# A change to a kernel

A Trainium2 kernel in raw Bass. Each change is traced through the code before it is run; then its result is given, and at the end why.

## The inputs

From the reference program:

~~~python
kernel_name = 'mk_prb_d1_jaxref_r4_9857e3'
_drawn_inputs = setup_inputs
def setup_inputs(seed: int=0):
    np.random.seed(seed)
    _w = jnp.asarray
    def _L0_attn_setup():
        import jax, jax.numpy as jnp
        import numpy as np
        import math
        DIM, NHEAD, WINDOW = (256, 16, 128)
        DK = DIM // NHEAD
        key = jax.random.key(seed)
        k1, k2, k3 = jax.random.split(key, 3)
        x = jax.random.normal(k1, (4, 512, DIM), dtype=jnp.float32)
        w_qkv = jax.random.normal(k2, (3 * DIM, DIM), dtype=jnp.float32) * (1.0 / math.sqrt(DIM))
        w_proj = jax.random.normal(k3, (DIM, DIM), dtype=jnp.float32) * (1.0 / math.sqrt(DIM))
        return {'x': x, 'w_qkv': w_qkv, 'w_proj': w_proj}
    _L0_attn_in = _L0_attn_setup()
    def _L0_ffn_setup():
        import jax, jax.numpy as jnp
        import numpy as np
        B, S, H, I, E, K = (2, 128, 256, 128, 64, 8)
        key = jax.random.key(seed)
        ks = jax.random.split(key, 8)
        return {'hidden_states': jax.random.normal(ks[0], (B, S, H), dtype=jnp.float32), 'router_w': jax.random.normal(ks[1], (H, E), dtype=jnp.float32) * 0.02, 'shared_gate_w': jax.random.normal(ks[2], (H, I), dtype=jnp.float32) * 0.02, 'shared_up_w': jax.random.normal(ks[3], (H, I), dtype=jnp.float32) * 0.02, 'shared_down_w': jax.random.normal(ks[4], (I, H), dtype=jnp.float32) * 0.02, 'expert_gate_k': jax.random.normal(ks[5], (E, H, I), dtype=jnp.float32) * 0.02, 'expert_up_k': jax.random.normal(ks[6], (E, H, I), dtype=jnp.float32) * 0.02, 'expert_down_k': jax.random.normal(ks[7], (E, I, H), dtype=jnp.float32) * 0.02}
    _L0_ffn_in = _L0_ffn_setup()
    _d = {'L0_attn_x': _L0_attn_in['x'], 'L0_attn_w_qkv': _L0_attn_in['w_qkv'], 'L0_attn_w_proj': _L0_attn_in['w_proj'], 'L0_ffn_router_w': _L0_ffn_in['router_w'], 'L0_ffn_shared_gate_w': _L0_ffn_in['shared_gate_w'], 'L0_ffn_shared_up_w': _L0_ffn_in['shared_up_w'], 'L0_ffn_shared_down_w': _L0_ffn_in['shared_down_w'], 'L0_ffn_expert_gate_k': _L0_ffn_in['expert_gate_k'], 'L0_ffn_expert_up_k': _L0_ffn_in['expert_up_k'], 'L0_ffn_expert_down_k': _L0_ffn_in['expert_down_k']}
    _x0 = _d['L0_attn_x']
    _d['L0_attn_x'] = jax.random.normal(jax.random.fold_in(jax.random.key(seed), 1), (4, 1024, 256), dtype=_x0.dtype)
    del _x0
    return _d
def setup_inputs(seed=0):
    import zlib
    import numpy as np
    out = dict(_drawn_inputs(seed))
    spreads = {}
    factors = {'L0_ffn_router_w': 8.0,
     'L0_ffn_shared_gate_w': 4.846,
     'L0_ffn_shared_up_w': 4.784,
     'L0_ffn_shared_down_w': 4.809,
     'L0_ffn_expert_gate_k': 8.0,
     'L0_ffn_expert_up_k': 8.0,
     'L0_ffn_expert_down_k': 8.0}
    for name, (base, spread) in spreads.items():
        noise = np.random.default_rng([zlib.crc32(name.encode()), seed]).standard_normal(out[name].shape)
        drawn = base * np.exp(spread * noise) if base else spread * noise
        out[name] = jnp.asarray(drawn.astype(out[name].dtype))
    for name, factor in factors.items():
        out[name] = (out[name] * factor).astype(out[name].dtype)
    return out
~~~

## The kernel

This version passes the check below. Parts that the changes do not touch are left out, as marked.

~~~python
from contextlib import ExitStack
from itertools import count
import numpy as np
import concourse.bass as bass
from concourse import mybir
F32 = mybir.dt.float32
BF16 = mybir.dt.bfloat16
I32 = mybir.dt.int32
ALU = mybir.AluOpType
ACT = mybir.ActivationFunctionType
AX = mybir.AxisListType
P = 128
B, T, D = 4, 1024, 256
NTOK = B * T
NTILE = NTOK // P
NH, DK = 16, 16
TT = T // P
NE, K, I = 64, 8, 128
# ... lines 19 to 21 left out
CH = 512
# ... lines 23 to 26 left out
KS = 6 * DK
KM = KS + 2
NU = B * NH
HG = 4
NG = NU // HG
# ... lines 32 to 36 left out
NACC = 4
XR = 16
WR = 8
MB = 3
E_F, AT_F, LOAD_F, SRC_F = range(4)
NFIELD = 4
NEW_BIT, PLACE_BIT = 7, 8
class Chain:
    def __init__(self, engine, semaphore, base=0):
        self.engine, self.semaphore, self.base, self.n = engine, semaphore, base, 0
    def done(self, instruction):
        instruction.then_inc(self.semaphore, 1)
        self.n += 1
    def wait(self):
        self.engine.wait_ge(self.semaphore, self.base + self.n)
def project(nc, ctx, x, w_qk, w_vr, c_f32, c_ids, keep):
    qk_d, rows_d, slots_d, meta_d, acc_d = keep["dram"]
    ident, cb, v_sb, meta, idx8, zeros, banks, fill_done = keep["sbuf"]
    before, ones_b = cb[:, P:2 * P], cb[:, 2 * P:3 * P]
    def sb(name, shape, dt=F32):
        return ctx.enter_context(nc.sbuf_tensor(name, shape, dt))
    def sem(name):
        return ctx.enter_context(nc.semaphore(name))
# ... lines 60 to 100 left out
    with nc.Block() as block:
        @block.sync
        def _(sp):
            def load(c, j):
                sp.dma_start(xin[:, j, :, :], x[bass.ds(c * TPC, TPC), :, :].rearrange("n p c -> p n c")
                             ).then_inc(x_in[j], 16)
# ... lines 107 to 114 left out
            def step(c, b, j, last):
# ... lines 116 to 118 left out
                for o in range(4):
                    sp.wait_ge(lo_ready, c * 4 + o + 3)
                    dst = qk_d[:, bass.ds(b * D + (o % 2) * P, P), o // 2, j * CH:(j + 1) * CH
                               ].rearrange("s p t -> p s t")
                    for first, n, part in SLOTS[o // 2]:
                        src = parts[:, j, o, part:part + 1, :].to_broadcast([P, n, CH]) if o < 2 else \
                            parts[:, j, o, part:part + n, :]
                        sp.dma_start(dst[:, first:first + n, :], src).then_inc(parts_out[j], 16)
# ... lines 127 to 135 left out
        def _(act):
            def copy_xT(c, j):
                act.wait_ge(turned, c + 2)
                nc.scalar.copy(xT[:, j, :, :], keep["psum"][:, 0:2, :]).then_inc(xT_ready, 1)
            def step(c, b, j, last):
# ... lines 141 to 148 left out
                for o in range(5):
# ... lines 150 to 153 left out
                    if o > 0:
                        act.wait_ge(rest_ready, c * 4 + o + 2)
                        nc.scalar.copy(parts[:, j, o - 1, 1, :], rest[:, (o - 1) % 2, :]).then_inc(mid_ready, 1)
# ... lines 157 to 188 left out
        def _(dve):
# ... lines 190 to 222 left out
            def normalise(c, b, j):
                dve.wait_ge(dve_a, c * VN + VN)
                dve.wait_ge(xn_copied, c + 1)
                if not (isinstance(c, int) and c == 0):
                    dve.wait_ge(turned, c)
                for t in range(TPC):
                    done = nc.vector.tensor_scalar(xn[:, j, t, :], xin[:, j, t, :], small[:, 5, t:t + 1],
                                                   small[:, 9, t:t + 1], ALU.subtract, ALU.mult)
                done.then_inc(xn_ready, 1)
# ... lines 232 to 260 left out
            def count(c):
# ... lines 262 to 266 left out
                nc.vector.tensor_tensor(base[:, bass.ds(c + 1, 1), :], base[:, bass.ds(c, 1), :],
                                        banks[7][:, 0:NE].unsqueeze(1), ALU.add).then_inc(dve_c, 1)
# ... lines 269 to 288 left out
            nc.vector.tensor_copy(ident[:, :], consts[:, 0:P]).then_inc(consts_ready, 1)
# ... lines 290 to 300 left out
        def _(pe):
# ... lines 302 to 308 left out
            def count(c):
# ... lines 310 to 313 left out
                nc.tensor.matmul(banks[6][:, 0:TPC * NE], before, tiles(TPC), start=True, stop=False,
                                 skip_group_check=True)
# ... lines 316 to 349 left out
def end_routing(nc, dve, chain, keep, last_ready, slots_ready, meta_ready):
    consts, chosen, base, slot, blk, blk_i, junk, top8, cols, meta_c = keep["routing"]
    idx8, blk_table = keep["sbuf"][4], keep["fill"][1]
# ... lines 353 to 371 left out
    chain.done(nc.vector.tensor_tensor(mine, mine, starts.unsqueeze(1).to_broadcast([P, NTILE, NE]), ALU.add))
# ... lines 373 to 375 left out
    for n in range(NTILE):
# ... lines 377 to 379 left out
    for c in range(MB):
        for f, of, col in ((0, one, c), (1, some, c), (2, some, MB + c)):
            chain.done(nc.vector.scalar_tensor_tensor(
                junk[:, :], ends, consts[:, 6 * P + col:6 * P + col + 1], of, ALU.is_le, ALU.mult,
                accum_out=cols[:, f, c:c + 1]))
# ... lines 385 to 408 left out
    chain.done(nc.vector.tensor_tensor(meta_c[:, LOAD_F, :], cols[:, 3, :], cols[:, 5, :], ALU.add))
    chain.wait()
    dve.sem_inc(meta_ready, 1)
def attend(nc, ctx, keep, onorm, x, w_proj, res, wp, m_in):
    qk_d, rows_d, slots_d, meta_d, acc_d = keep["dram"]
    ident, cb, v_sb, meta, idx8, zeros, banks, fill_done = keep["sbuf"]
    template, blk_table = keep["fill"]
    ident_b, mask_prev, mask_next = (cb[:, k * P:(k + 1) * P] for k in (0, 3, 4))
    def sb(name, shape, dt=F32):
        return ctx.enter_context(nc.sbuf_tensor(name, shape, dt))
    def sem(name):
        return ctx.enter_context(nc.semaphore(name))
# ... lines 421 to 445 stand in the diff
    s2_ready, p_ready, pv_done, o_read = sem("s2_ready"), sem("p_ready"), sem("pv_done"), sem("o_read")
    rows_in, scattered = sems("rows_in", RR), sems("scattered", RR)
    dve_tick, mask_ready, dve_r = sem("dve_tick"), sem("mask_ready"), sem("dve_r")
    last_ready, slots_ready, meta_ready, meta_out, meta_in = (
        sem("last_ready"), sem("slots_ready"), sem("meta_ready"), sem("meta_out"), sem("meta_in"))
# ... lines 451 to 504 stand in the diff
            sp.wait_ge(meta_in, 16)
        @block.tensor
        def _(pe):
            def masks(bank, i, n):
                if i > 0:
                    last = nc.tensor.matmul(banks[bank][:, 0:P], ident_b, mask_prev, start=False,
                                            stop=(i == TT - 1), skip_group_check=True)
                if i < TT - 1:
# ... lines 513 to 618 stand in the diff
            nc.vector.memset(va[:, :, :, DK:DK + 1], 1.0).then_inc(va_const, 1)
            nc.vector.tensor_copy(mask_q[:, 0:P], mask_prev).then_inc(mask_ready, 1)
# ... lines 621 to 688 stand in the diff
                last_regs, any_regs = ([pool.alloc_register(f"{name}{8 * i + k}") for k in range(8)]
                                       for name in ("last_block", "any_block"))
                pool.load(last_regs, blk_table[0:1, 0, 8 * i:8 * i + 8])
                pool.load(any_regs, blk_table[0:1, 1, 8 * i:8 * i + 8])
                for k in range(8):
                    at = bass.RuntimeValue.of_register_unchecked(last_regs[k], min_val=0, max_val=NB_ROUTED - 1)
                    some = bass.RuntimeValue.of_register_unchecked(any_regs[k], min_val=0, max_val=1)
                    pool.dma_start(slots_d[bass.ds(at * P, P), :], template[:, :], cond=some).then_inc(filled, 16)
            def load(i, j):
                if not is_first(i) or j >= RR:
                    pool.wait_ge(scattered[j % RR], i * (16 * K) + (16 * K) * (j // RR))
                    pool.sem_inc(pool_tick, 1)
                pool.dma_start(row_ring[:, j % RR, :], rows_d[bass.ds(i * (RR * P) + j * P, P), :]
                               ).then_inc(rows_in[j % RR], 16)
            def scatter(i, j):
                pool.wait_ge(rows_in[j], i * 16 + 16)
                pool.sem_inc(pool_tick, 1)
                nc.gpsimd.tensor_copy(idx_ring[:, j, :].unsqueeze(1), idx8[:, bass.ds(i * RR + j, 1), :]
                                      ).then_inc(idx_ready, 1)
                pool.wait_ge(idx_ready, i * RR + (j + 1))
                pool.sem_inc(pool_tick, 1)
                for k in range(K):
                    nc.gpsimd.indirect_dma_start(
                        out=slots_d, out_offset=bass.IndirectOffsetOnAxis(ap=idx_ring[:, j, k:k + 1], axis=0),
                        in_=row_ring[:, j, :], in_offset=None).then_inc(scattered[j], 16)
            def step(i, last):
                for j in range(RR):
# ... lines 716 to 722 stand in the diff
            for i in range(NE // 8):
                fill(i)
            pool.wait_ge(slots_ready, 1)
            pool.wait_ge(fill_done, 16)
            pool.wait_ge(filled, 16 * NE)
            step(0, False)
            with pool.Fori(1, NTILE // RR - 1) as i:
                step(i, False)
            step(NTILE // RR - 1, True)
            for j in range(RR):
                pool.wait_ge(scattered[j], 16 * K * (NTILE // RR))
def merge(nc, ctx, keep, onorm, res, wp, m_in, loads):
    ident, banks = keep["sbuf"][0], keep["sbuf"][6]
    def sb(name, shape, dt=F32):
        return ctx.enter_context(nc.sbuf_tensor(name, shape, dt))
    def sem(name):
        return ctx.enter_context(nc.semaphore(name))
# ... lines 740 to 744 left out
    with nc.Block() as block:
        @block.sync
        def _(sp):
            loads["half"](sp, 0, 0)
        @block.gpsimd
        def _(pool):
            pool.sem_inc(turned, 2)
            with pool.Fori(0, B) as b:
                for t in range(TT):
                    pool.wait_ge(turned, b * TT + t + 1)
                    pool.sem_inc(tick, 1)
                    src = onorm[:, bass.ds(b * (4 * TT), 4 * TT), :].rearrange("p (g t) c -> p g t c", g=4)[:, :, t, :]
# ... lines 757 to 759 left out
        def _(pe):
            def turn(b, t):
                pe.wait_ge(turned_read, b * TT + t)
                pe.wait_ge(stage_ready, b * TT + t + 1)
                for h in range(2):
                    last = nc.tensor.transpose(banks[t % 2][:, h * P:(h + 1) * P],
                                               stage[:, t % 2, h * P:(h + 1) * P], ident[:, :])
# ... lines 767 to 779 left out
            pe.wait_ge(m_in, 16 * (1 + HG))
            pe.wait_ge(stage_ready, 1)
            for h in range(2):
                last = nc.tensor.transpose(banks[0][:, h * P:(h + 1) * P], stage[:, 0, h * P:(h + 1) * P], ident[:, :])
            last.then_inc(turned, 1)
            with pe.Fori(0, B - 1) as b:
# ... lines 786 to 797 left out
        def _(dve):
            dve.sem_inc(proj_read, 2)
            dve.wait_ge(m_in, 16 * (1 + HG))
# ... lines 801 to 805 left out
def expert_loads(nc, ctx, keep, w_exp):
# ... lines 807 to 809 left out
    x_in = [ctx.enter_context(nc.semaphore(f"xb_in{i}")) for i in range(XR)]
    w_in = [ctx.enter_context(nc.semaphore(f"wb_in{i}")) for i in range(WR)]
    acc_free, y_ready = ctx.enter_context(nc.semaphore("acc_free")), ctx.enter_context(nc.semaphore("y_ready"))
# ... lines 813 to 817 left out
    def half(sp, i, h):
        first = isinstance(i, int) and i == 0
        src = fields(sp, 8, i, 8 * h, SRC_F, EMPTY)
        load = fields(sp, 8, i, 8 * h, LOAD_F, (WR << PLACE_BIT) - 1)
        for k in range(8):
            r = 8 * h + k
            if not first:
                sp.wait_ge(acc_free, i * XR + (r - XR + NACC + 1))
            sp.dma_start(xb[:, r, :], slots_d[bass.ds(src[k] * P, P), :]).then_inc(x_in[r], 16)
# ... lines 827 to 830 left out
            sp.dma_start(wb[:, bass.ds(place * WCOLS, WCOLS)],
                         w_exp[bass.ds(expert, 1), :, :].rearrange("e p n -> p (e n)"),
                         cond=(load[k] >> NEW_BIT) & 1).then_inc(w_in[r % WR], 16)
    return {"xb": xb, "wb": wb, "x_in": x_in, "w_in": w_in, "acc_free": acc_free, "y_ready": y_ready,
            "fields": fields, "half": half}
def experts(nc, ctx, keep, loads, w_exp):
    qk_d, rows_d, slots_d, meta_d, acc_d = keep["dram"]
    ident, cb, v_sb, meta, idx8, zeros, banks, fill_done = keep["sbuf"]
    def sb(name, shape, dt=F32):
        return ctx.enter_context(nc.sbuf_tensor(name, shape, dt))
    def sem(name):
        return ctx.enter_context(nc.semaphore(name))
    def sems(name, n):
        return [sem(f"{name}{i}") for i in range(n)]
# ... lines 845 to 853 left out
    added = sems("added", NACC)
# ... lines 855 to 862 left out
    def exists(i, r):
        return not (isinstance(i, int) and i == LAST) or r < XR
    def every(engine, step):
        step(0)
        with engine.Fori(1, LAST) as i:
            step(i)
        step(LAST)
    with nc.Block() as block:
# ... lines 871 to 877 left out
            def step(i):
                for h in range(XR // 8):
                    if not first(i) or h > 0:
                        loads["half"](sp, i, h)
                    if isinstance(i, int):
                        load_shared((2 if i == LAST else 0) + h)
# ... lines 884 to 887 left out
        def _(pe):
# ... lines 889 to 904 left out
            def turn_a(i, r):
                pe.wait_ge(act_ready, i * XR + r + 1)
                nc.tensor.transpose(banks[PA + r % 2][:, 0:P], a_sb[:, r % 2, :], ident[:, :]).then_inc(pa_ready, 1)
# ... lines 908 to 913 left out
            def step(i):
                for r in range(XR):
                    k = r % 8
                    if k == 0:
                        at = fields(pe, 10 if exists(i, r + 9) else 8, i, r, AT_F, (WR - 1) * WCOLS)
                    if exists(i, r + 3):
                        turn_x(i, r + 3)
                    if exists(i, r + 2):
                        gate_up(i, r + 2, at[k + 2])
                    if exists(i, r + 1):
                        turn_a(i, r + 1)
                    down(i, r, at[k])
# ... lines 926 to 946 left out
            def step(i):
                for r in range(XR):
                    if exists(i, r + 3):
                        copy_x(i, r + 3)
                    if exists(i, r + 2):
                        silu(i, r + 2)
# ... lines 953 to 959 left out
        def _(dve):
# ... lines 961 to 973 left out
            def step(i):
                for r in range(XR):
                    k = r % 8
                    if k == 0:
                        e = fields(dve, 10 if exists(i, r + 9) else 8, i, r, E_F, NE - 1)
                    if exists(i, r + 1):
                        copy_a(i, r + 1)
                    if exists(i, r + 2):
                        product(i, r + 2, e[k + 2])
                    dve.wait_ge(acc_free, i * XR + r + 1)
                    dve.wait_ge(y_ready, i * XR + r + 1)
                    nc.vector.tensor_copy(ys[:, r % NACC, :], banks[Y + r % 2][:, 0:D]).then_inc(ys_ready, 1)
# ... lines 986 to 991 left out
        def _(pool):
            def step(i):
                for r in range(XR):
                    if not first(i) or r >= NACC:
                        pool.wait_ge(added[r % NACC], i * (16 * XR // NACC) + 16 * (r // NACC))
                    pool.sem_inc(acc_free, 1)
                    pool.wait_ge(ys_ready, i * XR + r + 1)
                    pool.sem_inc(tick, 1)
                    nc.gpsimd.indirect_dma_start(
                        out=acc_d[r % NACC],
                        out_offset=bass.IndirectOffsetOnAxis(ap=xb[:, r, ID_COL:ROW].bitcast(I32), axis=0),
                        in_=ys[:, r % NACC, :], in_offset=None, compute_op=ALU.add).then_inc(added[r % NACC], 16)
            every(pool, step)
            for r in range(NACC):
                pool.wait_ge(added[r], 16 * (NB_ROUTED // NACC))
def finish(nc, ctx, keep, res, out):
    qk_d, rows_d, slots_d, meta_d, acc_d = keep["dram"]
    ident, banks = keep["sbuf"][0], keep["sbuf"][6]
    def sb(name, shape, dt=F32):
        return ctx.enter_context(nc.sbuf_tensor(name, shape, dt))
    def sem(name):
        return ctx.enter_context(nc.semaphore(name))
    def sems(name, n):
        return [sem(f"{name}{i}") for i in range(n)]
# ... lines 1016 to 1025 left out
    x_placed, acc_in = sem("x_placed"), sems("acc_in", S // 2)
# ... lines 1027 to 1035 left out
    def exists(q, t):
        return (t >= 0 or not first(q)) and (t < S or not (isinstance(q, int) and q == NQ - 1))
    def every(engine, step):
        step(0)
        with engine.Fori(1, NQ - 1) as q:
            step(q)
        step(NQ - 1)
    with nc.Block() as block:
        @block.sync
        def _(sp):
            def load(q, j):
                for k in range(NACC):
                    sp.dma_start(acc[:, j, k, :, :], acc_d[k][bass.ds(q * (S * P) + j * (2 * P), 2 * P), :]
                                 .rearrange("(n p) c -> p n c", p=P)).then_inc(acc_in[j], 16)
# ... lines 1050 to 1056 left out
        def _(pe):
# ... lines 1058 to 1073 left out
            def turn_a(q, t):
# ... lines 1075 to 1077 left out
                nc.tensor.transpose(banks[PA + t % 2][:, 0:P], a_sb[:, t % 2, :], ident[:, :]).then_inc(pa_ready, 1)
# ... lines 1079 to 1084 left out
            def step(q):
                for t in range(S):
                    if exists(q, t + 2):
                        turn_x(q, t + 2)
                    if exists(q, t + 1):
                        gate_up(q, t + 1)
                    turn_a(q, t)
                    if exists(q, t - 1):
                        down(q, t - 1)
# ... lines 1094 to 1100 left out
        def _(act):
# ... lines 1102 to 1117 left out
            def step(q):
                for t in range(S):
                    if exists(q, t + 2):
                        copy_x(q, t + 2)
                    if exists(q, t + 1):
                        silu(q, t + 1)
                    if t % 2 == 1 and exists(q, t - 2):
                        store(q, t // 2 - 1)
            def store(q, j):
                act.wait_ge(sum_ready, q * (S // 2) + (j + 1))
                act.dma_start(out[bass.ds(q * S + 2 * j, 2), :, :].rearrange("n p c -> p n c"),
                              res[:, bass.ds(q * S + 2 * j, 2), :]).then_inc(stored, 16)
# ... lines 1130 to 1137 left out
            act.wait_ge(stored, 16 * (NTILE // 2))
        @block.gpsimd
        def _(pool):
            with pool.Fori(0, NQ) as q:
                for j in range(S // 2):
                    pool.wait_ge(acc_in[j], q * (16 * NACC) + 16 * NACC)
# ... lines 1144 to 1146 left out
        def _(dve):
# ... lines 1148 to 1158 left out
            def add_y(q, t):
                j = t // 2
                dve.wait_ge(acc_in[j], q * (16 * NACC) + 16 * NACC)
# ... lines 1162 to 1175 left out
            def step(q):
                for t in range(S):
                    copy_a(q, t)
                    if exists(q, t + 1):
                        product(q, t + 1)
                    if exists(q, t - 1):
                        add_y(q, t - 1) if t > 0 else add_y_before(q)
                    if t % 2 == 0 and exists(q, t - 2):
                        add_pair(q, t // 2 - 1)
# ... lines 1185 to 1194 left out
def build(nc, x, w_qk, w_vr, w_proj, w_exp, c_f32, c_ids, out):
    with ExitStack() as ctx:
        def sb(name, shape, dt=F32):
            return ctx.enter_context(nc.sbuf_tensor(name, shape, dt))
        def dram(name, shape, dt=F32):
            return nc.dram_tensor(name, shape, dt, kind="Internal").ap()
        psum = ctx.enter_context(nc.psum_tensor("psum", [P, 8, 512], F32))
        keep = {
# ... lines 1203 to 1212 left out
            "sbuf": (sb("ident", [P, P]), sb("consts_bf16", [P, 5 * P], BF16), sb("v_sb", [P, NU, TT, DK]),
                     sb("block_table_row", [1, NFIELD, MB * P], I32), sb("slots_of_tokens", [P, NTILE, K], I32),
                     sb("zeros", [P, 1024]), [psum[:, i, :] for i in range(8)],
                     ctx.enter_context(nc.semaphore("fill_done"))),
# ... lines 1217 to 1219 left out
        res, wp = sb("res", [P, NTILE, D]), sb("wp", [P, 2, D])
        m_in = ctx.enter_context(nc.semaphore("m_in"))
        with ExitStack() as inner:
            onorm = inner.enter_context(nc.sbuf_tensor("onorm", [P, NG * TT, HG * DK], F32))
# ... lines 1224 to 1275 left out
~~~

## The check

Each version is built for the chip and then run in the instruction-level simulator with its race detector on. The run must end, and the outputs must be finite and agree with the reference within bounds. A version can fail by a data race, a semaphore race, a deadlock, NaN or inf, wrong values, a read of memory that it has not written, or a refusal by the build. The simulator fills memory that was never written with NaN and refuses most reads of bytes that still belong to an earlier tile.

## Change 1, to the kernel above

~~~diff
--- before.py
+++ after.py
@@ -421,25 +421,26 @@
     def sems(name, n):
         return [sem(f"{name}{i}") for i in range(n)]
     RR = 4
-    qk = sb("qk", [KM, HG, 2, T], BF16)
-    qT, kT = qk[:, :, 0, :], qk[:, :, 1, :]
+    LA = TT + 1
+    HT = TT // 2
+    HTOK = HT * P
+    qk = sb("qk", [KM, 2, HG, 2, T], BF16)
     va = sb("va", [P, HG, TT, 32])
     mask_q = sb("mask_q", [P, 3 * P])
     masked = sb("masked", [P, 2, 3 * P])
-    nmax = sb("nmax", [P, HG, TT])
-    nmax_b = sb("nmax_b", [P, HG, 2, TT], BF16)
-    nmaxT = sb("nmaxT", [2 * TT, HG, P], BF16)
-    pT = sb("pT", [P, 4, 3 * P])
+    nmax = sb("nmax", [P, 2, HG, HT])
+    nmax_b = sb("nmax_b", [P, 2, 2, HG, HT], BF16)
+    nmaxT = sb("nmaxT", [2 * HG * HT, 2, P], BF16)
+    pT = sb("pT", [P, 2 * HG, 3 * P])
     oT = sb("oT", [P, T])
-    rec = sb("rec", [P, TT // 2, HG])
+    rec = sb("rec", [P, HT, HG])
     row_ring = sb("row_ring", [P, RR, ROW])
     idx_ring = sb("idx_ring", [P, RR, K], I32)
     S1, S2, OB = 0, 3, 5
     misc = banks[7]
     misc_b = misc.bitcast(BF16)
-    both_o = keep["psum"][:, OB:OB + 2, :]
     va_const, va_ready = sem("va_const"), sem("va_ready")
-    qk_in, nrow_in = sems("qk_in", HG), sems("nrow_in", HG)
+    qk_in, nrow_in = sems("qk_in", 2), sems("nrow_in", 2)
     s1_ready, s1_free = sem("s1_ready"), sem("s1_free")
     hi_done, nmax_ready, misc_ready, misc_free, rec_ready = (
         sem("hi_done"), sem("nmax_ready"), sem("misc_ready"), sem("misc_free"), sem("rec_ready"))
@@ -451,54 +452,81 @@
     idx_ready, pool_tick, cleared, filled = sem("idx_ready"), sem("pool_tick"), sem("cleared"), sem("filled")
     def is_first(g):
         return isinstance(g, int) and g == 0
-    def maxima_write(g, hh):
-        return 1 + hh if is_first(g) else g * 6 - 1 + (0, 2, 4, 5)[hh]
-    def outputs_write(g, half):
-        return g * 6 - 1 + (1, 3)[half]
+    def reach(engine, semaphore, value):
+        if not isinstance(value, int) or value > 0:
+            engine.wait_ge(semaphore, value)
     def window(i):
         return max(i - 1, 0), min(i + 2, TT)
+    def q_ahead(g, j):
+        ahead, i = divmod(j + LA, TT)
+        return None if isinstance(g, int) and g + ahead >= NG else (ahead, i)
+    def outputs_write(g, half):
+        return g * 4 + half
+    def maxima_write(g, half):
+        return g * 4 + 2 + half
+    def every(engine, group):
+        group(0, 0)
+        group(1, 1)
+        with engine.Fori(1, NG // 2 - 1) as b:
+            for q in range(2):
+                group(b * 2 + q, q)
+        group(NG - 2, 0)
+        group(NG - 1, 1)
     with nc.Block() as block:
         @block.sync
         def _(sp):
-            def load(u, hh):
-                sp.dma_start(qk[0:KS, hh, :, :].rearrange("p s t -> p (s t)"),
-                             qk_d[:, bass.ds(u * DK, DK), :, :].rearrange("n d s t -> n d (s t)")
-                             ).then_inc(qk_in[hh], 16)
-            def maxima(hh, write):
+            def load(g, q, half):
+                for hh in range(HG):
+                    sp.dma_start(qk[0:KS, q, hh, :, half * HTOK:(half + 1) * HTOK],
+                                 qk_d[:, bass.ds(g * (HG * DK) + hh * DK, DK), :, half * HTOK:(half + 1) * HTOK]
+                                 .rearrange("n d s t -> n d s t")).then_inc(qk_in[half], 16)
+            def maxima(q, half, write):
                 sp.wait_ge(misc_free, write + 1)
-                sp.dma_start(qT[KS:KM, hh, :].rearrange("s (t q) -> s t q", t=TT), nmaxT[:, hh, :]
-                             ).then_inc(nrow_in[hh], 16)
+                for hh in range(HG):
+                    for s in range(2):
+                        sp.dma_start(qk[KS + s:KS + s + 1, q, hh, 0, half * HTOK:(half + 1) * HTOK],
+                                     nmaxT[s * HG * HT + hh * HT:s * HG * HT + (hh + 1) * HT, half, :]
+                                     ).then_inc(nrow_in[half], 16)
             def clear(g, k):
                 sp.dma_start(acc_d[k][bass.ds(g * (NTOK // NG), NTOK // NG), :].rearrange("(p n) c -> p (n c)", p=P),
                              zeros[:, 0:NTOK // NG * D // P]).then_inc(cleared, 16)
-            def group(g, last):
-                for hh in range(HG):
-                    if not (last and hh > 0):
-                        if not is_first(g) or hh > 0:
-                            sp.wait_ge(s2_ready, g * (HG * TT) + hh * TT)
-                        load(g * HG + hh + 3, (hh + 3) % HG)
-                    if not (last and hh == HG - 1):
-                        maxima((hh + 1) % HG, maxima_write(g, hh))
-                    clear(g, hh)
-                    if last:
-                        n = NTILE // HG
-                        sp.dma_start(res[:, hh * n:(hh + 1) * n, :],
-                                     x[hh * n:(hh + 1) * n, :, :].rearrange("n p c -> p n c")).then_inc(m_in, 16)
-            for hh in range(3):
-                load(hh, hh)
+            def group(g, q):
+                if not is_first(g):
+                    if not (isinstance(g, int) and g == NG - 1):
+                        sp.wait_ge(s2_ready, g * (HG * TT))
+                        load(g + 1, 1 - q, 1)
+                    maxima(q, 1, g * 4 - 1)
+                for k in range(NACC):
+                    clear(g, k)
+                if q_ahead(g, 0) is not None:
+                    maxima(1 - q, 0, maxima_write(g, 0))
+                if not (isinstance(g, int) and g >= NG - 2):
+                    sp.wait_ge(s2_ready, g * (HG * TT) + HG * (HT + 1))
+                    load(g + 2, q, 0)
+            load(0, 0, 0)
+            load(0, 0, 1)
+            load(1, 1, 0)
+            load(1, 1, 1)
             sp.dma_start(slots_d[EMPTY * P:(EMPTY + 1) * P, :], template[:, :]).then_inc(fill_done, 16)
-            maxima(0, 0)
-            group(0, False)
-            group(1, False)
+            maxima(0, 0, 0)
+            maxima(0, 1, 1)
+            group(0, 0)
+            group(1, 1)
             sp.wait_ge(meta_ready, 1)
             sp.dma_start(meta_d.rearrange("f (c p) -> p f c", p=P), keep["routing"][9][:, :, :],
                          allow_slow_non_contiguous=True).then_inc(meta_out, 16)
-            with sp.Fori(2, NG - 1) as g:
-                group(g, False)
+            with sp.Fori(1, NG // 2 - 1) as b:
+                for q in range(2):
+                    group(b * 2 + q, q)
             sp.wait_ge(meta_out, 16)
             sp.dma_start(meta[:, :, :], meta_d.unsqueeze(0)).then_inc(meta_in, 16)
             sp.dma_start(wp[:, :, :], w_proj).then_inc(m_in, 16)
-            group(NG - 1, True)
+            group(NG - 2, 0)
+            for k in range(HG):
+                n = NTILE // HG
+                sp.dma_start(res[:, k * n:(k + 1) * n, :],
+                             x[k * n:(k + 1) * n, :, :].rearrange("n p c -> p n c")).then_inc(m_in, 16)
+            group(NG - 1, 1)
             for k in range(NACC):
                 sp.dma_start(acc_d[k][NTOK:NTOK + P, :], zeros[:, 0:D]).then_inc(cleared, 16)
             sp.wait_ge(cleared, 16 * (NG + 1) * NACC)
@@ -513,106 +541,144 @@
                     last = nc.tensor.matmul(banks[bank][:, n - P:n], ident_b, mask_next, start=False, stop=True,
                                             skip_group_check=True)
                 return last
-            def scores_q(g, ahead, i):
-                hh, n = ahead % HG, ahead * TT + i
+            def scores_q(g, q, i, hh):
                 lo, hi = window(i)
-                back = {0: 2, 1: 2, 2: 5}.get(i, 3)
-                if not is_first(g) or n >= back:
-                    pe.wait_ge(s1_free, g * (HG * TT) + (n - back + 1))
-                nc.tensor.matmul(banks[S1 + i % 3][:, 0:(hi - lo) * P], qT[0:KS, hh, i * P:(i + 1) * P],
-                                 kT[0:KS, hh, lo * P:hi * P], start=True, stop=True).then_inc(s1_ready, 1)
-            def scores_k(g, hh, j):
+                m = i * HG + hh
+                back = {0: 2, 1: 2, 2: 5}.get(m, 3)
+                reach(pe, s1_free, g * (HG * TT) + (m - back + 1))
+                nc.tensor.matmul(banks[S1 + m % 3][:, 0:(hi - lo) * P], qk[0:KS, q, hh, 0, i * P:(i + 1) * P],
+                                 qk[0:KS, q, hh, 1, lo * P:hi * P], start=True, stop=True).then_inc(s1_ready, 1)
+            def scores_k(g, q, j, hh):
                 lo, hi = window(j)
-                if not is_first(g) or hh > 0 or j > 1:
-                    pe.wait_ge(p_ready, g * (HG * TT) + (hh * TT + j - 1))
-                nc.tensor.matmul(banks[S2 + j % 2][:, 0:(hi - lo) * P], kT[0:KM, hh, j * P:(j + 1) * P],
-                                 qT[0:KM, hh, lo * P:hi * P], start=True, stop=False, skip_group_check=True)
-                masks(S2 + j % 2, j, (hi - lo) * P).then_inc(s2_ready, 1)
-            def values(g, n):
-                hh, j = n // TT % HG, n % TT
+                reach(pe, p_ready, g * (HG * TT) + (j * HG + hh - 1))
+                nc.tensor.matmul(banks[S2 + hh % 2][:, 0:(hi - lo) * P], qk[0:KM, q, hh, 1, j * P:(j + 1) * P],
+                                 qk[0:KM, q, hh, 0, lo * P:hi * P], start=True, stop=False, skip_group_check=True)
+                masks(S2 + hh % 2, j, (hi - lo) * P).then_inc(s2_ready, 1)
+            def values(g, j, part):
                 lo, hi = window(j)
-                pe.wait_ge(p_ready, g * (HG * TT) + (n + 1))
-                for bank in range(2):
-                    a, b = max(lo, 4 * bank), min(hi, 4 * bank + 4)
+                cut = HT if lo < HT < hi else lo + 2
+                a, b = ((lo, cut), (cut, hi))[part]
+                for hh in range(HG):
                     if a < b:
+                        bank = a // HT
                         last = nc.tensor.matmul(
-                            banks[OB + bank][32 * hh:32 * hh + 32, (a - 4 * bank) * P:(b - 4 * bank) * P],
-                            va[:, hh, j, :], pT[:, j % 4, (a - lo) * P:(b - lo) * P],
-                            start=(j == (0, 3)[bank]), stop=(j == (4, 7)[bank]), skip_group_check=True)
-                last.then_inc(pv_done, 1)
-            def turn_maxima(g, ahead, write):
-                pe.wait_ge(nmax_ready, g * HG + (ahead + 1))
-                if not (isinstance(write, int) and write == 0):
-                    pe.wait_ge(misc_free, write)
-                nc.tensor.transpose(misc_b[0:2 * TT, 0:P],
-                                    nmax_b[:, ahead % HG, :, :].rearrange("p s t -> p (s t)"),
+                            banks[OB + bank][32 * hh:32 * hh + 32, (a - HT * bank) * P:(b - HT * bank) * P],
+                            va[:, hh, j, :], pT[:, (j % 2) * HG + hh, (a - lo) * P:(b - lo) * P],
+                            start=(part == 0 and j == 0) or (part == 1 and j == 3),
+                            stop=(part, j) in ((0, 4), (0, 7)), skip_group_check=True)
+                if part == 1 or b == hi:
+                    if part == 0 or a < b:
+                        last.then_inc(pv_done, 1)
+            def turn_maxima(done, half, write):
+                pe.wait_ge(nmax_ready, done)
+                reach(pe, misc_free, write)
+                nc.tensor.transpose(misc_b[0:2 * HG * HT, 0:P],
+                                    nmax_b[:, half, :, :, :].rearrange("p s h t -> p (s h t)"),
                                     ident_b).then_inc(misc_ready, 1)
             def turn_outputs(g, half):
-                pe.wait_ge(o_read, g)
-                pe.wait_ge(misc_free, outputs_write(g, half))
-                for t in range(4):
+                pe.wait_ge(o_read, g * 2 + (half + 1))
+                pe.wait_ge(misc_free, outputs_write(g + 1, half))
+                for t in range(HT):
                     last = nc.tensor.transpose(misc[:, t * P:(t + 1) * P],
-                                               oT[:, (4 * half + t) * P:(4 * half + t + 1) * P], ident[:, :])
+                                               oT[:, (HT * half + t) * P:(HT * half + t + 1) * P], ident[:, :])
                 last.then_inc(misc_ready, 1)
-            def group(g, last):
+            def before_values(g, j):
+                pe.wait_ge(p_ready, g * (HG * TT) + HG * (j + 1))
+                if j == 0:
+                    pe.wait_ge(va_ready, g * 2 + 1)
+                    reach(pe, o_read, g * 2 - 1)
+                if j == 3:
+                    reach(pe, o_read, g * 2)
+                if j == HT:
+                    pe.wait_ge(va_ready, g * 2 + 2)
+            def step(g, q, j):
+                ahead = q_ahead(g, j)
+                if j == 0:
+                    pe.wait_ge(nrow_in[0], g * (16 * 2 * HG) + 16 * 2 * HG)
+                if j == 3:
+                    pe.wait_ge(nrow_in[1], g * (16 * 2 * HG) + 16 * 2 * HG)
+                if ahead is not None:
+                    gq, i = g + ahead[0], ahead[1]
+                    qq = (q + ahead[0]) % 2
+                    if i == 0:
+                        pe.wait_ge(qk_in[0], gq * (16 * HG) + 16 * HG)
+                    if i == 3:
+                        pe.wait_ge(qk_in[1], gq * (16 * HG) + 16 * HG)
+                before = (g, j - 1) if j > 0 else (g - 1, TT - 1)
+                exists = j > 0 or not is_first(g)
+                for pair in range(2):
+                    for hh in (2 * pair, 2 * pair + 1):
+                        scores_k(g, q, j, hh)
+                        if ahead is not None:
+                            scores_q(gq, qq, i, hh)
+                    if exists:
+                        if pair == 0:
+                            before_values(*before)
+                        values(*before, pair)
+                if j == 0 and not is_first(g):
+                    turn_outputs(g - 1, 0)
+                if j == 2 and not is_first(g):
+                    turn_outputs(g - 1, 1)
+                if j == 4 and q_ahead(g, 0) is not None:
+                    turn_maxima(g * 2 + 3, 0, maxima_write(g, 0))
+                if j == 7 and q_ahead(g, 0) is not None:
+                    turn_maxima(g * 2 + 4, 1, maxima_write(g, 1))
+            def group(g, q):
+                for j in range(TT):
+                    step(g, q, j)
+            for f in range(LA):
+                g, i = divmod(f, TT)
+                if i == 0:
+                    pe.wait_ge(qk_in[0], (g + 1) * 16 * HG)
+                if i == 3:
+                    pe.wait_ge(qk_in[1], (g + 1) * 16 * HG)
                 for hh in range(HG):
-                    pe.wait_ge(va_ready, g * HG + (hh + 1))
-                    pe.wait_ge(nrow_in[hh], g * 16 + 16)
-                    for j in range(TT):
-                        scores_k(g, hh, j)
-                        if j == 1 and not (last and hh == HG - 1):
-                            turn_maxima(g, hh + 1, maxima_write(g, hh))
-                        if j == 2 and hh == 0 and not is_first(g):
-                            pe.wait_ge(o_read, g)
-                        if hh * TT + j > 1 or not is_first(g):
-                            values(g, hh * TT + j - 2)
-                        if not (last and hh > 1):
-                            if j == 0:
-                                pe.wait_ge(qk_in[(hh + 2) % HG], g * 16 + (16 if hh < 2 else 32))
-                            scores_q(g, hh + 2, j)
-                        if j == 4 and hh < 2 and not is_first(g):
-                            turn_outputs(g, hh)
-            for hh in range(2):
-                pe.wait_ge(qk_in[hh], 16)
-                for i in range(TT):
-                    scores_q(0, hh, i)
+                    scores_q(g, g, i, hh)
             pe.wait_ge(va_const, 3)
-            turn_maxima(0, 0, 0)
-            group(0, False)
-            with pe.Fori(1, NG - 1) as g:
-                group(g, False)
-            group(NG - 1, True)
-            for n in range(HG * TT - 2, HG * TT):
-                values(NG - 1, n)
+            turn_maxima(1, 0, 0)
+            turn_maxima(2, 1, 1)
+            every(pe, group)
+            before_values(NG - 1, TT - 1)
+            values(NG - 1, TT - 1, 0)
             for half in range(2):
-                pe.wait_ge(o_read, NG)
-                pe.wait_ge(misc_free, NG * 6 - 2 + half)
-                for t in range(4):
-                    last = nc.tensor.transpose(misc[:, t * P:(t + 1) * P],
-                                               oT[:, (4 * half + t) * P:(4 * half + t + 1) * P], ident[:, :])
-                last.then_inc(misc_ready, 1)
+                turn_outputs(NG - 1, half)
         @block.scalar
         def _(act):
-            def group(g, last):
+            def exponentials(g, j, hh):
+                lo, hi = window(j)
+                if hh == 0:
+                    reach(act, pv_done, g * TT + (j - 1))
+                act.wait_ge(s2_ready, g * (HG * TT) + (j * HG + hh + 1))
+                nc.scalar.activation(pT[:, (j % 2) * HG + hh, 0:(hi - lo) * P], banks[S2 + hh % 2][:, 0:(hi - lo) * P],
+                                     ACT.Exp).then_inc(p_ready, 1)
+            def copy_values(g, half):
                 for hh in range(HG):
-                    for j in range(TT):
-                        lo, hi = window(j)
-                        n = hh * TT + j
-                        if not is_first(g) or n > 3:
-                            act.wait_ge(pv_done, g * (HG * TT) + (n - 3))
-                        act.wait_ge(s2_ready, g * (HG * TT) + (n + 1))
-                        nc.scalar.activation(pT[:, j % 4, 0:(hi - lo) * P], banks[S2 + j % 2][:, 0:(hi - lo) * P],
-                                             ACT.Exp).then_inc(p_ready, 1)
-                        if n == 1 and not is_first(g):
-                            copy_outputs(g)
-            def copy_outputs(g):
-                act.wait_ge(pv_done, g * (HG * TT))
-                nc.scalar.copy(oT.rearrange("p (b q) -> p b q", b=2), both_o).then_inc(o_read, 1)
-            group(0, False)
-            with act.Fori(1, NG - 1) as g:
-                group(g, False)
-            group(NG - 1, True)
-            copy_outputs(NG)
+                    last = nc.scalar.copy(va[:, hh, half * HT:(half + 1) * HT, 0:DK],
+                                          v_sb[:, bass.ds(g * HG + hh, 1), half * HT:(half + 1) * HT, :]
+                                          .rearrange("p o t d -> p (o t) d"))
+                last.then_inc(va_ready, 1)
+            def copy_outputs(g, half):
+                act.wait_ge(pv_done, g * TT + (HT + 1, TT)[half])
+                if not is_first(g):
+                    act.wait_ge(misc_ready, outputs_write(g, half) + 1)
+                nc.scalar.copy(oT[:, half * HTOK:(half + 1) * HTOK], banks[OB + half]).then_inc(o_read, 1)
+            def group(g, q):
+                for j in range(TT):
+                    for hh in range(HG):
+                        exponentials(g, j, hh)
+                        if hh == 1:
+                            if j == 1 and not is_first(g):
+                                copy_outputs(g - 1, 1)
+                                copy_values(g, 1)
+                            if j == 5 and not (isinstance(g, int) and g == NG - 1):
+                                act.wait_ge(pv_done, g * TT + HT)
+                                copy_values(g + 1, 0)
+                            if j == 6:
+                                copy_outputs(g, 0)
+            copy_values(0, 0)
+            copy_values(0, 1)
+            every(act, group)
+            copy_outputs(NG - 1, 1)
         @block.vector
         def _(dve):
             nc.vector.memset(va[:, :, :, DK + 1:32], 0.0).then_inc(va_const, 1)
@@ -621,68 +687,66 @@
             nc.vector.memset(mask_q[:, P:2 * P], 0.0).then_inc(mask_ready, 1)
             nc.vector.tensor_copy(mask_q[:, 2 * P:3 * P], mask_next).then_inc(mask_ready, 1)
             dve.wait_ge(mask_ready, 3)
-            def maxima(g, ahead, i):
-                hh = ahead % HG
+            def maxima(g, i, hh):
                 lo, hi = window(i)
-                dve.wait_ge(s1_ready, g * (HG * TT) + (ahead * TT + i + 1))
-                if not is_first(g) or ahead * TT + i > 1:
-                    dve.wait_ge(s1_free, g * (HG * TT) + (ahead * TT + i - 1))
+                m = i * HG + hh
+                dve.wait_ge(s1_ready, g * (HG * TT) + (m + 1))
+                reach(dve, s1_free, g * (HG * TT) + (m - 1))
                 dve.sem_inc(dve_tick, 1)
                 side = 0 if i > 0 else P
-                nc.vector.tensor_tensor_reduce(masked[:, i % 2, 0:(hi - lo) * P], banks[S1 + i % 3][:, 0:(hi - lo) * P],
+                nc.vector.tensor_tensor_reduce(masked[:, m % 2, 0:(hi - lo) * P], banks[S1 + m % 3][:, 0:(hi - lo) * P],
                                                mask_q[:, side:side + (hi - lo) * P], -1.0, -NEG, ALU.add, ALU.min,
-                                               accum_out=nmax[:, hh, i:i + 1]).then_inc(s1_free, 1)
-            def split_maxima(g, ahead):
-                hh = ahead % HG
-                dve.wait_ge(s1_free, g * (HG * TT) + (ahead * TT + TT))
-                nc.vector.tensor_copy(nmax_b[:, hh, 0, :], nmax[:, hh, :]).then_inc(hi_done, 1)
-                dve.wait_ge(hi_done, g * HG + (ahead + 1))
-                nc.vector.tensor_tensor(nmax_b[:, hh, 1, :], nmax[:, hh, :], nmax_b[:, hh, 0, :],
+                                               accum_out=nmax[:, i // HT, hh, i % HT:i % HT + 1]).then_inc(s1_free, 1)
+            def split_maxima(g, half):
+                dve.wait_ge(s1_free, g * (HG * TT) + (half + 1) * HG * HT)
+                nc.vector.tensor_copy(nmax_b[:, half, 0, :, :], nmax[:, half, :, :]).then_inc(hi_done, 1)
+                dve.wait_ge(hi_done, g * 2 + (half + 1))
+                nc.vector.tensor_tensor(nmax_b[:, half, 1, :, :], nmax[:, half, :, :], nmax_b[:, half, 0, :, :],
                                         ALU.subtract).then_inc(nmax_ready, 1)
-            def copy_maxima(hh, write):
+            def copy_maxima(g, half, write):
                 dve.wait_ge(misc_ready, write + 1)
-                nc.vector.tensor_copy(nmaxT[:, hh, :], misc_b[0:2 * TT, 0:P]).then_inc(misc_free, 1)
-            def copy_values(g, ahead):
-                nc.vector.tensor_copy(va[:, ahead % HG, :, 0:DK],
-                                      v_sb[:, bass.ds(g * HG + ahead, 1), :, :].rearrange("p o t d -> p (o t) d")
-                                      ).then_inc(va_ready, 1)
-            def normalise(g, half, write, done):
-                dve.wait_ge(misc_ready, write + 1)
-                o = misc.rearrange("p (t h c) -> p t h c", t=TT // 2, h=HG)
+                reach(dve, nrow_in[half], g * (16 * 2 * HG))
+                nc.vector.tensor_copy(nmaxT[:, half, :], misc_b[0:2 * HG * HT, 0:P]).then_inc(misc_free, 1)
+            def normalise(g, half):
+                dve.wait_ge(misc_ready, outputs_write(g + 1, half) + 1)
+                o = misc.rearrange("p (t h c) -> p t h c", t=HT, h=HG)
                 nc.vector.reciprocal(rec[:, :, :], o[:, :, :, DK]).then_inc(rec_ready, 1)
-                dve.wait_ge(rec_ready, done)
-                dst = onorm[:, bass.ds(g * TT + half * (TT // 2), TT // 2), :]
+                dve.wait_ge(rec_ready, g * 2 + (half + 1))
+                dst = onorm[:, bass.ds(g * TT + half * HT, HT), :]
                 nc.vector.tensor_tensor(dst.rearrange("p t (h d) -> p t h d", h=HG), o[:, :, :, 0:DK],
-                                        rec[:, :, :].unsqueeze(3).to_broadcast([P, TT // 2, HG, DK]),
+                                        rec[:, :, :].unsqueeze(3).to_broadcast([P, HT, HG, DK]),
                                         ALU.mult).then_inc(misc_free, 1)
-            def group(g, last):
+            def group(g, q):
+                for j in range(TT):
+                    ahead = q_ahead(g, j)
+                    for hh in range(HG):
+                        if ahead is not None:
+                            maxima(g + ahead[0], ahead[1], hh)
+                        if hh == 1:
+                            if j == 0 and not is_first(g):
+                                copy_maxima(g, 1, g * 4 - 1)
+                            if j == 1 and not is_first(g):
+                                normalise(g - 1, 0)
+                            if j == 3 and not is_first(g):
+                                normalise(g - 1, 1)
+                            if j == 5 and q_ahead(g, 0) is not None:
+                                copy_maxima(g + 1, 0, maxima_write(g, 0))
+                    if j == 2 and ahead is not None:
+                        split_maxima(g + 1, 0)
+                    if j == 6 and ahead is not None:
+                        split_maxima(g + 1, 1)
+            for f in range(LA):
+                g, i = divmod(f, TT)
                 for hh in range(HG):
-                    if not (last and hh == HG - 1):
-                        if not is_first(g) or hh == 3:
-                            dve.wait_ge(pv_done, g * (HG * TT) + (hh - 2) * TT)
-                        copy_values(g, hh + 1)
-                    for i in range(TT):
-                        if i == 1 and not (last and hh == HG - 1):
-                            copy_maxima((hh + 1) % HG, maxima_write(g, hh))
-                        if not (last and hh > 1):
-                            maxima(g, hh + 2, i)
-                        if i == 4 and hh < 2 and not is_first(g):
-                            normalise(g - 1, hh, outputs_write(g, hh), g * 2 - 1 + hh)
-                    if not (last and hh > 1):
-                        split_maxima(g, hh + 2)
-            copy_values(0, 0)
-            for hh in range(2):
-                for i in range(TT):
-                    maxima(0, hh, i)
-                split_maxima(0, hh)
-            copy_maxima(0, 0)
+                    maxima(g, i, hh)
+                if f % HT == HT - 1:
+                    split_maxima(0, f // HT)
+            copy_maxima(0, 0, 0)
+            copy_maxima(0, 1, 1)
             end_routing(nc, dve, Chain(dve, dve_r), keep, last_ready, slots_ready, meta_ready)
-            group(0, False)
-            with dve.Fori(1, NG - 1) as g:
-                group(g, False)
-            group(NG - 1, True)
+            every(dve, group)
             for half in range(2):
-                normalise(NG - 1, half, NG * 6 - 2 + half, NG * 2 - 1 + half)
+                normalise(NG - 1, half)
         @block.gpsimd
         def _(pool):
             def fill(i):
@@ -716,7 +780,7 @@
                     if not last or j + 2 < RR:
                         load(i, j + 2)
                     scatter(i, j)
-            nc.gpsimd.memset(kT[KS:KM, :, :], 1.0).then_inc(va_const, 1)
+            nc.gpsimd.memset(qk[KS:KM, :, :, 1, :], 1.0).then_inc(va_const, 1)
             for j in range(2):
                 load(0, j)
             pool.wait_ge(last_ready, 1)
~~~

### Trace

1. The diff, in its order.
   - Setup: `qk` becomes `[98, 2, 4, 2, 1024]` bf16, with a group parity. `nmax`, `nmax_b` and `nmaxT` gain a half. `pT` has 8 slots. `qk_in` and `nrow_in` shrink from four semaphores (per head) to two (per half).
   - Helpers: `reach`, `q_ahead` (lookahead of 9 steps), `maxima_write`, `outputs_write`, `every`.
   - SP: `load(g, q, half)` is four DMAs on `qk_in[half]`; `maxima` is eight DMAs on `nrow_in[half]`; the prologue has four loads.
   - PE: heads become the inner loop. Banks S1 0-2, S2 3-4, OB 5-6, misc 7.
   - ACT: takes over `copy_values`; output copies are split by bank.
   - DVE: maxima, split, copies and normalise are reindexed.
   - Pool: the memset of ones covers both parities.

2. Space: `qk` grows from 16 to 32 KiB per partition and `pT` from 6 to 12 KiB. The other allocations are partly left out, so the total cannot be formed.

3. S1 ring. Within a group m = 4i+hh runs 0..31 and the bank is m%3. For m=0 the previous user of bank 0 is m=30 of the group before, back 2. For m=1 it is 31, back 2. For m=2 it is 29, back 5. Otherwise back is 3. `{0: 2, 1: 2, 2: 5}` fits, and `reach` waits for m-back+1 frees. `masked` alternates by m%2, guarded by `s1_free` m-1.

4. S2 ring. `scores_k` m uses bank hh%2 = m%2 and waits `p_ready` >= 32g+m-1, so exponential m-2 has finished. Closed for every trip.

5. Does `pv_done` rise once per j?
   - j=0: (0,2),(2,2): part 0 ends at hi and increments; part 1 is empty and does not.
   - j=1: (0,2),(2,3): part 1 only.
   - j=3: (2,4),(4,5): part 1. j=4: (3,4),(4,6): part 1.
   - j=7: (6,8): part 0 only. Eight per group.
   - Bank 5 opens at part 0, j=0 and ends at j=4; bank 6 opens at part 1, j=3 and ends at j=7. Heads occupy separate quadrants. By the Trainium skill's PSUM page a first matmul clears bits over the bank in its quadrant, so later columns overwrite first and then add. The sums are sound.

6. `pT` reuse: exponentials of j wait `pv_done` >= 8g+j-1, so values j-2 are finished. Slot (j%2)*4+hh is free.

7. Outputs.
   - Bank 5 is copied at `pv_done` 8g+5 and bank 6 at 8g+8. PE reopens them after `o_read` 2g-1 (previous group's half 0) and 2g (half 1).
   - `oT` rewriting waits `misc_ready` >= 4g+half+1, the earlier transposes of that half. Closed.
   - `va` half 0 for g+1 is written after `pv_done` 8g+4; half 1 after 8g. PE waits `va_ready` 2g+1 and 2g+2 at j=0 and j=4.

8. misc order. Writes 0 and 1 are prologue maxima; group 0 makes 2 and 3; group 1 makes outputs 4, 5 and maxima 6, 7; group g makes 4g..4g+3.
   - At g=1 PE turns at j=0, 2, 4, 7 and DVE frees at j=1, 3, 5 and the next group's j=0.
   - The j=7 turn needs `nmax_ready` 2g+4, given by the split at j=6 after i=7. The j=4 turn needs 2g+3, given at j=2 after i=3.
   - SP sends the second half at the next group with write 4g-1, before PE's j=3 needs it. No cycle appears.
   - For NG-1 = 15, `q_ahead` is None throughout. For NG-2 only j=7 is None. The tail turns use 64 and 65, and `normalise` waits 65 and 66.

9. Correction rows: nmaxT row s*16+hh*4+t matches `"p s h t -> p (s h t)"`, and each DMA moves four rows of 128 into one run of 512. `nrow_in[half]` rises by 128 per group. PE waits 128(g+1), and the next group's rows for that half are only sent after later turns on PE, which follow that wait. `copy_maxima` waits 128g before rewriting `nmaxT`. Closed.

10. Reuse of `qk`. `load(g + 2, q, 0)` waits for 20 score matmuls of group g. Those are j=0..4, and j=5 reads only query blocks 4-6, so half 0 is free. `load(g + 1, 1 - q, 1)` waits for all of group g-1. PE's i=3 is the first to touch block 4, and it waits `qk_in[1]`. The memory ordering holds.

11. Question: in the loop, can two loads on one `qk_in[half]` be in flight together? `load(g+2, q, 0)` follows scores of group g, j=4. PE waited for group g+1's half 0 at step 7 of group g-1, before those scores. Half 1 of g+1 follows all of group g-1, in whose step 2 PE waited for group g's half 1. Steady state closes.

12. The same question for the prologue. SP issues `load(0, 0, 0)`, `load(0, 0, 1)`, `load(1, 1, 0)`, `load(1, 1, 1)` with no wait between.
   - `qk_in[0]` therefore has eight DMAs outstanding, 128 in all: four for group 0 and four for group 1.
   - PE at f=0 executes `pe.wait_ge(qk_in[0], (g + 1) * 16 * HG)`, that is 64. It asks for 128 only at f=8.
   - `qk_in[1]` is the same: 64 at f=3, with 128 outstanding.

13. Does the common SP queue order these increments? The Trainium skill's DMA page says completion is not FIFO per issuing engine, and that two DMAs in flight sharing one semaphore can fill each other's count before the earlier data has landed. Engines that finish their shares of `load(1, 1, 0)` early can supply part of the 64 while a share of `load(0, 0, 0)` is missing. `scores_q(0, 0, 0, hh)` would then read `qk[:, 0, ...]` during its write. The old prologue loaded heads 0, 1 and 2 on three different semaphores, so each wait of 16 had one possible source; the change removed that.

14. Could another wait close it? Before f=0 PE has only the `qk_in[0]` wait among the printed lines, and nothing on SP stands between the loads. The later wait for 128 comes after the group 0 reads. It stays open.

15. Weighing: rings, counts, flags and buffer reuse hold in the loop and at the tail. The fault is at the first PE wait of the block, present on every schedule as an ambiguity of increments. The consequent read of unlanded data depends on timing and ranks below it. The residual uncertainties are space and how strictly the detector treats one queue. The forecast is a semaphore race on `qk_in`.

Verdict before the run: it fails with a semaphore race (chance of passing: 14 in 100).

### Result

The version failed with a semaphore race.

~~~text
SemaphoreRace: SP (I-1517) increments semaphore 137:qk_in0 from 64 to 80 and is not ordered after PE (I-1855)'s wait for it >= 64, which can be met by SP (I-1509) (incremented it to 16), SP (I-1510) (incremented it to 32), SP (I-1511) (incremented it to 48), SP (I-1512) (incremented it to 64) and also by SP (I-1510) (incremented it to 32), SP (I-1511) (incremented it to 48), SP (I-1512) (incremented it to 64) and this update: on hardware the wait may pass after either.
~~~

## Trying a fix

Steps 12 and 13 found this. I-1509 to I-1512 are `load(0, 0, 0)`, I-1517 is the first DMA of `load(1, 1, 0)`, and I-1855 is PE's wait for 64. A repair must order each group 1 load after group 0's 64 on its semaphore; `qk_in[1]` repeats the slip.

~~~diff
--- before.py
+++ after.py
@@ -506,5 +506,7 @@
             load(0, 0, 0)
             load(0, 0, 1)
+            sp.wait_ge(qk_in[0], 16 * HG)
             load(1, 1, 0)
+            sp.wait_ge(qk_in[1], 16 * HG)
             load(1, 1, 1)
             sp.dma_start(slots_d[EMPTY * P:(EMPTY + 1) * P, :], template[:, :]).then_inc(fill_done, 16)
~~~

Each second load now follows all four increments that PE's wait for 64 counts, so it cannot supply part of that count. SP waits only for its own earlier loads, so no cycle arises, and no total changes. In the loop the `s2_ready` waits already come after PE's waits for the preceding loads. The remaining risk is a later fault that this stop hid, such as one in values or in another semaphore; the recount found none. Chance of passing: 82 in 100.

The patched version deadlocked.

~~~text
DeadlockException: Deadlock detected!
simulate(): machine quiescent with 17 timeline(s) still parked — deadlock:
  Core 0: DVE waits for PE, PE waits for DVE.
  The program has branches, so an instruction said to be still to come may never run.
  Core 0: DVE is stuck at I-5847 (Reciprocal, kernel.py:715): misc_ready (Sem145) is 62 and must be >= 65. PE I-3775 (Matmult, kernel.py:584) would add 1, but comes 3 instructions after I-3772, where PE is stuck; 1 more instruction would add to i
~~~

### A second try, on top of the first

The first fault is gone: the run now reaches the block's tail, where a fault that it hid shows. `normalise(NG - 1, 0)` waits for `misc_ready` at `outputs_write(16, 0) + 1`, that is 65, with the count at 62. The last maxima are group 14's, writes 58 and 59. Group 15 writes only group 14's outputs, 60 and 61, so the final outputs are writes 62 and 63. The changed `outputs_write` gives 64 and 65, as if group 15 had also turned maxima. The `misc_free` wait in `turn_outputs(NG - 1, 0)` then asks for 64, while DVE has freed 62, so each waits for the other. Step 8 accepted these tail numbers wrongly. The message is cut after "would add to i". The helper serves both engines, so the repair belongs there.

~~~diff
--- before.py
+++ after.py
@@ -462,4 +462,6 @@
         return None if isinstance(g, int) and g + ahead >= NG else (ahead, i)
     def outputs_write(g, half):
+        if isinstance(g, int) and g == NG:
+            return g * 4 - 2 + half
         return g * 4 + half
     def maxima_write(g, half):
~~~

At the tail PE now waits for `misc_free` 62 and 63, and DVE for `misc_ready` 63 and 64, which match the writes made. Only the calls with `g + 1` equal to 16 take the new branch; ACT's largest argument is 15, so its waits for 61 and 62 stay. Since DVE had reached its final group, little of this block remains untried. The risk left is wrong values or an ordering fault in a later block. Chance of passing: 90 in 100.

The patched version passed the check.

The pass confirms both patches together. The second run had already shown the race gone; no chip ran the patched version. The two patches cure both faults, and the first gives up the overlap of group 1's first loads with group 0's on the same half.

The first try's "A repair must order each group 1 load after group 0's 64" is too strong: a separate semaphore for each parity of each half would also do, and so would ordering the group 1 loads after PE's waits for 64. Its "the recount found none" missed the tail deadlock.

## Why change 1 failed

The deciding rule is that an increment the wait did not count must be ordered after the wait, or after the increments that the wait counted. The changed prologue gave neither. Before the change each prologue load of a head had its own `qk_in[hh]`, so a wait for 16 had one source.

The second fault follows from another rule: a wait on a running count of writes can be met only if that many writes are made. The last group turns no maxima, so the regular formula overshoots by two. The earlier kernel wrote the tail numbers separately, as `NG * 6 - 2 + half`, which already left out the maxima turns that are not made.

A chip could be harmed by the first fault. By the Trainium skill's DMA page, completion is not FIFO per issuing engine, and two in-flight DMAs that share a semaphore can pass a wait before the first has landed. `scores_q` could then read stale `qk`.

The trace in hindsight. Steps 12 to 14 decided the first fault, with the right cause and counts.

Step 8 is false where it says "The tail turns use 64 and 65, and `normalise` waits 65 and 66." Its "group g makes 4g..4g+3" fails for group 15, which makes only 60 and 61, and its "No cycle appears" holds for the loop but not for the tail. With 62 writes before the tail, PE and DVE deadlock there, as the second run showed. The tail turns are writes 62 and 63, and `normalise` needs 63 and 64; the patched version uses these and passed.

Step 15 repeats the slip: "rings, counts, flags and buffer reuse hold in the loop and at the tail". The tail count does not hold.

The first result confirms that the checker does not take one queue as ordering these increments. That version was built and reached the race detector, which settles the space doubt in step 2.

To carry over. When several DMAs share a semaphore, list at each wait the increments that it does not count, prologue included, and check that each is ordered after the wait or after the increments that it counts. When a write-number formula is reused after the last group, recount the writes that group actually makes.
